# A change to a kernel

A Trainium2 kernel in raw Bass. Each change is traced through the code before it is run; then its result is given, and at the end why.

## The inputs

From the reference program:

~~~python
kernel_name = 'mk_flamingo_gated_d1_seqx_r2_e57c05'
~~~

The reference program's inputs, by name, type and shape:

~~~text
x: float32 [8, 100, 512]
ctx_1024: float32 [8, 722, 512]
mask_BxS2_bk0: bool [8, 722]
g_xattn: float32 [1]
g_ffn: float32 [1]
L0_xattn_Wq: float32 [512, 32]
L0_xattn_bq: float32 [32]
L0_xattn_Wk: float32 [512, 32]
L0_xattn_bk: float32 [32]
L0_xattn_Wv: float32 [512, 32]
L0_xattn_bv: float32 [32]
L0_xattn_Wout: float32 [512, 512]
L0_xattn_bout: float32 [512]
L0_ffn_router_w: float32 [8, 512]
L0_ffn_w13: float32 [8, 512, 2048]
L0_ffn_w2: float32 [8, 1024, 512]
~~~

## The kernel

This version passes the check below. Parts that the changes do not touch are left out, as marked.

~~~python
from contextlib import ExitStack
import concourse.bass as bass
from concourse import mybir
ALU = mybir.AluOpType
ACT = mybir.ActivationFunctionType
F32 = mybir.dt.float32
F32R = mybir.dt.float32r
I32 = mybir.dt.int32
U32 = mybir.dt.uint32
U8 = mybir.dt.uint8
AX = mybir.AxisListType
P = 128
# ... lines 13 to 16 left out
def gated_block(nc, x, xT, ctx_in, mask, smalls, Wout, bout, w13, w2, out):
    NB, SQ, H = x.shape
    SK = ctx_in.shape[3]
    D = 32
    E, NQ, _, UW = w13.shape
    HC = H // P
    QW = UW // HC // 2
    I = NQ * QW
    IC = I // P
    T = NB * SQ
    HK = SK // 2
    KJ = -(-HK // P)
    KT = 2 * KJ
    KP = KJ * P
    VW = 2 * D
    U = 120
    U2 = 2 * U
    CAP = (-(-T // U) + 1) * U
# ... lines 35 to 37 left out
    QC = QW // P
# ... lines 39 to 41 left out
    QR = D + E
# ... lines 43 to 45 left out
    assert CAP == STEPS * U2 and 2 * T > (E + 1) * U and 2 + (2 * T // U + E) // 2 + E // 2 < TILES - 1 and U <= P and U2 <= QW
    mask = mask.bitcast(U8).rearrange("(p n) -> p n", p=P)
    es = ExitStack()
    with es:
        def sem(name):
            return es.enter_context(nc.semaphore(name))
        def sb(stack, name, shape, dt=F32):
            return stack.enter_context(nc.sbuf_tensor(name, shape, dt))
        xn2_d = nc.dram_tensor("xn2_d", [T, H], F32).ap()
        lists_d = nc.dram_tensor("lists_d", [ROWS, 3], I32).ap()
        weights_d = nc.dram_tensor("weights_d", [2 * T, 1], I32).ap()
        out_rows = out.rearrange("b s d -> (b s) d")
        turnA = es.enter_context(nc.psum_tensor("turnA", [P, 1024], F32))
        turnB = es.enter_context(nc.psum_tensor("turnB", [P, 1024], F32))
        kvp = es.enter_context(nc.psum_tensor("kvp", [P, 1024], F32))
        scp = es.enter_context(nc.psum_tensor("scp", [P, 1024], F32))
        outp = turnA[:, 0:512]
        vP = kvp[:, 512:512 + KT * D]
        qr = turnA[0:SQ, 512:512 + VW + E]
        hd = turnA[:, 600:600 + SQ]
        l9 = turnA[0:SQ, 720:720 + E + 1]
# ... lines 67 to 74 stand in the diff
        stage2 = sb(es, "stage2", [P, IC, H])
        w13h = sb(es, "w13h", [P, NQ, HC, 2 * QW], F32R)
        w13l = sb(es, "w13l", [P, NQ, HC, 2 * QW], F32R)
        bounds = sb(es, "bounds", [1, 3], I32)
        task_row = sb(es, "task_row", [1, TILES], I32)
        task_e = sb(es, "task_e", [1, TILES], I32)
        xg = sb(es, "xg", [P, H])
        yw = sb(es, "yw", [P, H])
        ent_next = sb(es, "ent_next", [U, 2, 4], I32)
        ent_now = sb(es, "ent_now", [U, 2, 4], I32)
        ent = sb(es, "ent", [U, 2, 4], I32)
        a = ExitStack()
        NC, NX, NT, N2 = 3, NB, 3, 4
# ... lines 88 to 91 left out
        wsum = sb(a, "wsum", [P, H])
        sm = sb(a, "sm", [P, NSM])
        x2 = [yw[0:SQ, :], xg[0:SQ, :]] + [sb(a, f"x2{i}", [SQ, H])[:] for i in range(N2 - 2)]
        xn2 = sb(a, "xn2", [SQ, NB, H])
        pick = sb(a, "pick", [SQ, NB, P])
        p_num = sb(a, "p_num", [SQ, P])
        ints = pick[:, NB - 1, :].bitcast(I32)
# ... lines 99 to 127 left out
        empty = pick[0:LP, 1:3, :].rearrange("p b n -> p (b n)")[:, 0:ROWS // LP * 3].bitcast(I32).rearrange("p (r t) -> p r t", t=3)
# ... lines 129 to 140 left out
        rs2 = [sb(a, f"rs2{i}", [SQ, 3]) for i in range(2)]
# ... lines 142 to 155 left out
        w2h = sb(es, "w2h", [P, IC, H], F32R)
        w2l = sb(es, "w2l", [P, IC, H], F32R)
        xTh = sb(es, "xTh", [P, HC, U2], F32R)
        xTl = sb(es, "xTl", [P, HC, U2], F32R)
        sg = [sb(es, f"sg{i}", [P, QW]) for i in range(2)]
        h_t = sb(es, "h_t", [P, NQ, QW])
        xg_b = sb(es, "xg_b", [U, H])
        yw_b = sb(es, "yw_b", [U, H])
        hTh = sb(es, "hTh", [P, IC, U2], F32R)
        hTl = sb(es, "hTl", [P, IC, U2], F32R)
        xg_k = [xg[0:U, :], xg_b[:]]
        yw_k = [yw[0:U, :], yw_b[:]]
        names = """x_in0 x_in1 x_in2 x_in3 x_in4 x_in5 x_in6 x_in7 xT_in0 xT_in1 xT_in2 ctx_in0 ctx_in1 ctx_in2 small_in wout_in bout_in mask_in
        lists_set lists_put0 lists_put1 out_put0 out_put1 out_put2 out_put3 xn2_put weights_put lists_sent
        ident_made ones_made inv_made sel_made zero_made iotas_made empty_made mask_made emask_made tanh_done
        wmean_done wqr_made brow_made wout_added wsum_done wsum_made wsum_turned wsumT_copied wrw_done pick_made wx9_made
# ... lines 172 to 178 stand in the diff
        cnt_done nt_ready cum_done cums_made tabs_made table_done rows_read tiles_ready""".split()
        S = {n: sem(n) for n in names}
        names2 = """st13_0 st13_1 st13_2 st13_3 st2_0 st2_1
        w_hi w_lo gu_done silu_done h_done ht_done hh_done hl_done y_half y_done y_ready
        list_in first_in weight_in0 weight_in1 gathered0 gathered1 yw_free ent_kept ent_copied y_added last_added xg_turned xh_done xl_done""".split()
        S.update({n: sem(n) for n in names2})
        block = es.enter_context(nc.Block())
        ROUNDS = range(-1, NB + 3)
        def live(b):
            return 0 <= b < NB
        def ring(name, n, b):
            return S[f"{name}{b % n}"], 16 * (b // n + 1)
        def unit_of(weights, unit):
            gate_up, down = weights
            if unit < 2 * NQ:
                q, r = unit // 2, unit % 2
                rows = slice(r * HC // 2, (r + 1) * HC // 2)
                return gate_up[:, q, rows, :]
# ... lines 197 to 202 left out
        def _(sp):
            def load_x(b):
                sp.dma_start(xn2[:, b, :], x[b]).then_inc(S[f"x_in{b % NX}"], 16)
# ... lines 206 to 239 left out
            for u in range(2):
                sp.dma_start(stage2[:, u * IC // 2:(u + 1) * IC // 2, :], w2[0, u].rearrange("p (c n) -> p c n", n=H)
# ... lines 242 to 244 left out
            def weights_of(t):
# ... lines 246 to 250 left out
                def half(u):
                    sp.wait_ge(S["w_lo"], t * W_UNITS - 1 + u)
                    sp.dma_start(stage2[:, u * IC // 2:(u + 1) * IC // 2, :],
                                 w2[bass.ds(e, 1), u].rearrange("o p (c n) -> p (o c) n", n=H)
# ... lines 255 to 272 left out
        def _(pe):
            def query(b):
                pe.wait_ge(*ring("xT_in", NT, b))
                if b >= 4:
                    pe.wait_ge(S["lg_made"], b - 2)
                for c in range(HC):
                    mm = pe.matmul(qr, xT_t[b % NT][:, c, :], wqr[:, c, :], start=(c == 0), stop=(c == HC - 1))
                mm.then_inc(S["q_done"], 1)
# ... lines 281 to 285 left out
            def project(b):
                pe.wait_ge(*ring("ctx_in", NC, b))
                for c in range(HC):
                    for strip in range(4):
                        half = strip % 2
                        o = (O_K if strip < 2 else O_V) + c * D
                        mm = pe.matmul(kvp[strip * D:(strip + 1) * D, 0:HK], sm[:, o:o + D],
                                       ctx_t[b % NC][:, c, half * HK:(half + 1) * HK], start=(c == 0), stop=(c == HC - 1))
                mm.then_inc(S["proj_done"], 1)
            def turn_prob(b):
# ... lines 296 to 298 left out
                for half in range(2):
                    for j in range(KJ):
                        o = half * 512 + j * SQ
                        mm = pe.transpose(turnB[:, o:o + SQ], prob[b % 2][:, half, j * P:(j + 1) * P], ident[0:SQ, 0:SQ])
                mm.then_inc(S["prob_turned"], 1)
            def turn_values(b):
                pe.wait_ge(S["qT_copied"], b + 1)
                pe.wait_ge(S["kv_copied"], b + 1)
                if b == 0:
                    pe.wait_ge(S["zero_made"], 1)
                for j in range(KJ):
                    mm = pe.transpose(vP[:, j * VW:(j + 1) * VW], kv[b % 2][VW:2 * VW, j * P:(j + 1) * P], ident[VW:2 * VW, VW:2 * VW])
                mm.then_inc(S["v_turned"], 1)
            def scores(b):
                for half in range(2):
                    rows = slice(half * D, (half + 1) * D)
                    mm = pe.matmul(scp[0:SQ, half * 512:half * 512 + HK], qT[b % 2][rows, :], kv[b % 2][rows, 0:HK], start=True, stop=True)
                mm.then_inc(S["scores_done"], 1)
            def heads(b):
# ... lines 318 to 321 left out
                if b >= 1:
                    pe.wait_ge(S["lg_made"], b)
                for j in range(KJ):
                    for half in range(2):
                        mm = pe.matmul(hd[half * VW:(half + 1) * VW, :], vn[b % 2][:, 2 * j + half, :], probT[:, half * KJ + j, :],
                                       start=(j == 0), stop=(j == KJ - 1))
                mm.then_inc(S["head_done"], 1)
            def ranks(b):
                pe.wait_ge(S["both_made"], b + 1)
                pe.wait_ge(S["taken_made"], b + 1)
                pe.matmul(rank, tri[:], both[:], start=True, stop=False)
                pe.matmul(rank, ones[0:SQ, 0:SQ], taken[:, b, :], start=False, stop=True).then_inc(S["rank_done"], 1)
            def outputs(b):
                pe.wait_ge(S["head_copied"], b + 1)
                pe.matmul(l9, headT[:], wx9[:], start=True, stop=True).then_inc(S["low_done"], 1)
                if b >= 1:
                    pe.wait_ge(S["x2_ready"], b)
                pe.matmul(outp[0:SQ, :], headT[:], wsum[:], start=True, stop=True).then_inc(S["out_done"], 1)
# ... lines 340 to 350 stand in the diff
                pe.wait_ge(S["bout_in"], 16)
                pe.wait_ge(S["brow_made"], 3)
                pe.matmul(outp, sel, stage2[:, HC, :], start=True, stop=False)
                pe.matmul(outp, brow, bout_r, start=False, stop=True).then_inc(S["wsum_done"], 1)
            def turn_weights():
                pe.wait_ge(S["wsum_made"], 1)
                for c in range(HC):
                    mm = pe.transpose(outp[:, c * P:(c + 1) * P], wsum[:, c * P:(c + 1) * P], ident[:])
                mm.then_inc(S["wsum_turned"], 1)
            def route_weights():
# ... lines 361 to 363 left out
                for c in range(HC):
                    mm = pe.matmul(small8[:, 0:E], wsumT[:, c, :], wqr[:, c, VW:VW + E], start=(c == 0), stop=(c == HC - 1))
                mm.then_inc(S["wrw_done"], 1)
            pe.wait_ge(S["inv_made"], 1)
            pe.wait_ge(S["small_in"], 16)
            for c in range(HC):
                mm = pe.matmul(small8, inv_h, sm[:, c * QR:(c + 1) * QR], start=(c == 0), stop=(c == HC - 1))
            mm.then_inc(S["wmean_done"], 1)
# ... lines 372 to 375 left out
            for i in range(-1, NB):
                if live(i):
# ... lines 378 to 380 left out
                if live(i - 1):
# ... lines 382 to 384 left out
                if live(i + 1):
# ... lines 386 to 388 left out
                if live(i):
# ... lines 390 to 393 left out
                if live(i - 1):
                    heads(i - 1)
                if live(i + 1):
# ... lines 397 to 399 left out
                if live(i - 2):
                    ranks(i - 2)
                if live(i - 1) and i != 1:
                    outputs(i - 1)
            for b in range(3):
                pick_rows(b, range(HC))
            turn_prob(NB - 1)
            pick_rows(3, range(HC // 2))
            heads(NB - 1)
            ranks(NB - 2)
            pick_rows(3, range(HC // 2, HC))
            outputs(NB - 1)
            pick_rows(4, range(HC))
            ranks(NB - 1)
            pe.matmul(count, taken[:, NB - 1, :], ones[0:SQ, 0:1], start=True, stop=False)
            pe.matmul(count, both[:], ones[0:SQ, 0:1], start=False, stop=True).then_inc(S["cnt_done"], 1)
            pick_rows(5, range(HC))
            pick_rows(6, range(HC))
# ... lines 418 to 424 stand in the diff
            def turn_x(t, k, step=1):
                pe.wait_ge(S[f"gathered{k}"], 16 * t)
# ... lines 427 to 434 stand in the diff
                terms = ((xTh, w13h), (xTl, w13h), (xTh, w13l))
# ... lines 436 to 441 stand in the diff
            def turn_h(t, q):
                if q == 0:
                    pe.wait_ge(S["y_ready"], 2 * t + 2)
                pe.wait_ge(S["h_done"], 8 * t + 2 * q + 10)
                pe.wait_ge(S["hl_done"], 8 * t + 8 + max(2 * q - 2, 0))
                for j in range(QC):
                    o = (q % 2) * 512 + j * U
                    mm = pe.transpose(kvp[:, o:o + U], h_t[0:U, q, j * P:(j + 1) * P], ident[0:U, 0:U])
                mm.then_inc(S["ht_done"], 2)
            def down(t, q):
                if q == 0:
                    pe.wait_ge(S["y_ready"], 2 * t + 2)
                if q % 2 == 0:
                    pe.wait_ge(S["w_lo"], t * W_UNITS + 2 * NQ + 1 + q // 2)
                pe.wait_ge(S["hl_done"], 8 * t + 2 * q + 10)
                terms = ((hTh, w2h), (hTl, w2h), (hTh, w2l))
                for j in range(q * QC, (q + 1) * QC):
                    for i, (hp, wp) in enumerate(terms):
                        mm = pe.matmul(scp[0:U, 512:512 + H], hp[:, j, 0:U], wp[:, j, :],
                                       start=(j == 0 and i == 0), stop=(j == IC - 1 and i == 2))
                if q == NQ // 2 - 1:
                    mm.then_inc(S["y_half"], 1)
# ... lines 464 to 470 stand in the diff
                turn_h(t, 1)
                gate_up(t, 3)
                down(t, 0)
                turn_h(t, 2)
                turn_h(t, 3)
                turn_x(t + 1, 0, 1 if pair_next else 2)
                down(t, 1)
                if pair_next:
                    pe.wait_ge(S["hl_done"], 8 * t + 14)
                    turn_x(t + 1, 1)
                down(t, 2)
                down(t, 3)
            def gate_up_pair(t, r):
                if r == 0:
                    pe.wait_ge(S["xl_done"], 2 * t + 2)
                pe.wait_ge(S["h_done"], 8 * t + r + 5)
                q, j = r // 2, r % 2
                bank = (turnA, turnB)[r // 2 % 2][:, j * 512:(j + 1) * 512]
                terms = ((w13h, xTh), (w13h, xTl), (w13l, xTh))
                for part in range(2):
                    cols = slice(part * QW + j * P, part * QW + (j + 1) * P)
                    for c in range(HC):
                        if part == 0 and j == 0 and c % (HC // 2) == 0:
                            pe.wait_ge(S["w_lo"], t * W_UNITS + 2 * q + c // (HC // 2) + 1)
                        for i, (wp, xp) in enumerate(terms):
                            mm = pe.matmul(bank[:, part * U2:(part + 1) * U2], wp[:, q, c, cols], xp[:, c, :],
                                           start=(c == 0 and i == 0), stop=(c == HC - 1 and i == 2))
                mm.then_inc(S["gu_done"], 1)
            def down_pair(t, u):
# ... lines 500 to 503 left out
                for k in range(2):
                    for j in range(u * IC // 2, (u + 1) * IC // 2):
                        if k == 0:
                            pe.wait_ge(S["hl_done"], 8 * t + j + 9)
                        for i, (hp, wp) in enumerate(terms):
                            mm = pe.matmul((scp, kvp)[k][0:U, 512:512 + H], hp[:, j, k * U:(k + 1) * U], wp[:, j, :],
                                           start=(j == 0 and i == 0), stop=(j == IC - 1 and i == 2))
                    if u == 1:
                        mm.then_inc(S["y_done"], 1)
                if u == 0:
                    mm.then_inc(S["y_half"], 1)
# ... lines 515 to 530 left out
        def _(act):
# ... lines 532 to 536 left out
            def softmax_exp(b):
# ... lines 538 to 541 left out
                act.activation(prob[b % 2][:, :, 0:HK], scp[0:SQ].rearrange("p (a n) -> p a n", a=2)[:, :, 0:HK], ACT.Exp, bias=sig[:, 2:3], scale=sig[:, 1:2]
                               ).then_inc(S["exp_done"], 1)
            def copy_kv(b):
                act.wait_ge(S["proj_done"], b + 1)
                if b >= 2:
                    act.wait_ge(S["scores_done"], b - 1)
                act.activation(kv[b % 2][:, 0:HK], kvp[:, 0:HK], ACT.Identity, bias=sm[:, O_KVB:O_KVB + 1]
                               ).then_inc(S["kv_copied"], 1)
            def copy_probT(b):
                act.wait_ge(S["prob_turned"], b + 1)
                if b >= 1:
                    act.wait_ge(S["head_done"], b)
                act.activation(probT[:].rearrange("p (a k) s -> p a (k s)", a=2),
                               turnB[:].rearrange("p (a n) -> p a n", a=2)[:, :, 0:KJ * SQ], ACT.Copy
# ... lines 556 to 563 stand in the diff
                act.wait_ge(S["x2_ready"], b + 1)
                act.dma_start(out[b], x2[b % N2]).then_inc(S[f"out_put{b % N2}"], 16)
            def logit_exp(b):
                act.wait_ge(S["nlmax_done"], b + 1)
                act.activation(e8[:, b, :], ltop[b % 2][:], ACT.Exp, bias=rs2[b % 2][:, 2:3], scale=rs2[b % 2][:, 0:1], accum_out=e8s[:, b:b + 1]
                               ).then_inc(S["lexp_done"], 1)
            def copy_head(b):
                act.wait_ge(S["head_done"], b + 1)
                if b >= 1:
                    act.wait_ge(S["out_done"], b)
                act.activation(headT[:], hd, ACT.Copy).then_inc(S["head_copied"], 1)
            def copy_qT(b):
                act.wait_ge(S["q_turned"], b + 1)
                act.activation(qT[b % 2][:], qTp, ACT.Copy, scale=float(H) ** -0.5).then_inc(S["qT_copied"], 1)
            def scale_weights():
                act.wait_ge(S["wsum_done"], 1)
                act.wait_ge(S["tanh_done"], 1)
                act.activation(wsum[:], outp, ACT.Copy, scale=g_t[:, 0:1]).then_inc(S["wsum_made"], 1)
            def copy_turned_weights():
                act.wait_ge(S["wsum_turned"], 1)
                act.activation(yw[:], outp, ACT.Copy).then_inc(S["wsumT_copied"], 1)
            def split_hi(e, unit, last):
# ... lines 586 to 597 left out
                act.activation(dst, src, ACT.Copy).then_inc(S["w_hi"], 1)
            for i in range(-1, NB):
                if live(i - 1):
                    softmax_exp(i - 1)
                if live(i):
                    copy_kv(i)
                if live(i - 1):
# ... lines 605 to 609 left out
                if live(i - 1):
                    copy_head(i - 1)
                if live(i + 1):
# ... lines 613 to 617 left out
                if live(i - 2):
                    store_x2(i - 2)
                    normalise2(i - 2)
                    logit_exp(i - 2)
            softmax_exp(NB - 1)
            copy_probT(NB - 1)
            split_hi(0, 3, None)
            copy_head(NB - 1)
            store_x2(NB - 2)
            normalise2(NB - 2)
            logit_exp(NB - 2)
            for unit in (4, 5, 6):
# ... lines 630 to 637 stand in the diff
                               ).then_inc(S["xh_done"], step)
            def silu(t, q):
                act.wait_ge(S["gu_done"], 8 * t + 2 * q + 2)
                act.wait_ge(S["h_done"], 8 * t + (7, 8, 10, 12)[q])
                region = (turnA, turnB)[q // 2][0:U, (q % 2) * 512:(q % 2) * 512 + QW]
                act.activation(sg[q % 2][0:U, :], region, ACT.Silu).then_inc(S["silu_done"], 2)
            def h_hi(t, q):
                act.wait_ge(S["ht_done"], 8 * t + 2 * q + 10)
                act.wait_ge(S["y_done"], 2 * t + 2)
                o = (q % 2) * 512
                act.activation(hTh[:, q * QC:(q + 1) * QC, 0:U], kvp[:, o:o + QC * U].rearrange("p (j s) -> p j s", j=QC), ACT.Copy
                               ).then_inc(S["hh_done"], 2)
            def silu_pair(t, r):
                act.wait_ge(S["gu_done"], 8 * t + r + 1)
                act.wait_ge(S["h_done"], 8 * t + r + 7)
                gate = (turnA, turnB)[r // 2 % 2][:, (r % 2) * 512:(r % 2) * 512 + U2]
                act.activation(sg[r % 2][:, 0:U2], gate, ACT.Silu).then_inc(S["silu_done"], 1)
            def h_hi_pair(t, r):
                act.wait_ge(S["h_done"], 8 * t + r + 9)
                act.wait_ge(S["y_done"], 2 * t + 2)
                act.activation(hTh[:, r, :], h_t[:, r % NQ, 0:U2], ACT.Copy).then_inc(S["hh_done"], 1)
# ... lines 659 to 661 left out
            act.activation(rs2[0][:, 0:1], ident[0:SQ, 0:1], ACT.Silu)
            def y_out(t, k, done, step):
                act.wait_ge(S["y_done"], 2 * t + done)
                act.wait_ge(S["ent_copied"], t + 1)
                act.wait_ge(S["yw_free"], t + 1)
                act.activation(yw_k[k], (scp, kvp)[k][0:U, 512:512 + H], ACT.Copy, scale=ent[:, k, 3:4].bitcast(F32)
# ... lines 668 to 725 left out
            for j in range(N2):
                act.wait_ge(S[f"out_put{j}"], 16 * NB // N2)
# ... lines 728 to 735 left out
        def _(dve):
            dve.memset(inv_h, 1.0 / H).then_inc(S["inv_made"], 1)
# ... lines 738 to 752 left out
            def ln1_stats(b):
                dve.wait_ge(*ring("x_in", NX, b))
                dve.bn_stats(bn1[:], xn2[:, b, :]).then_inc(S["ln1_stat"], 1)
                dve.wait_ge(S["ln1_stat"], b + 1)
                if b >= 2:
                    dve.wait_ge(S["rstd1"], b - 1)
                dve.bn_aggr(ln1[b % 2][:], bn1[:]).then_inc(S["ln1_aggr"], 1)
            def fix_query(b):
                dve.wait_ge(S["q_done"], b + 1)
                dve.wait_ge(S["rstd1"], b + 1)
                if b >= 1:
                    dve.wait_ge(S["q_turned"], b)
                dve.scalar_tensor_tensor(out=qn[:].rearrange("p (r d) -> p r d", r=2), in0=qr[:, 0:VW].rearrange("p (r d) -> p r d", r=2),
                                         scalar=rs1[b % 2][:, 0:1],
                                         in1=sm[0:SQ, O_BQ:O_BQ + D].unsqueeze(1).to_broadcast([SQ, 2, D]),
                                         op0=ALU.mult, op1=ALU.add).then_inc(S["q_fixed"], 1)
                dve.tensor_copy(la[b % 3][:], qr[:, VW:VW + E]).then_inc(S["q_fixed"], 1)
            def make_values(b):
                dve.wait_ge(S["v_turned"], b + 1)
                if b == 0:
                    dve.wait_ge(S["emask_made"], 1)
                    dve.wait_ge(S["zero_made"], 1)
                if b >= 2:
                    dve.wait_ge(S["head_done"], b - 1)
                dve.tensor_tensor(vn[b % 2][:, :, 0:D], vP.rearrange("p (k d) -> p k d", d=D),
                                  emask[:, b, :].unsqueeze(2).to_broadcast([P, KT, D]), ALU.mult).then_inc(S["v_made"], 1)
            def score_stats(b):
                dve.wait_ge(S["scores_done"], b + 1)
                if b >= 1:
                    dve.wait_ge(S["sig_ready"], b)
                for j in range(2):
                    dve.bn_stats(bns[:, j, :], scp[0:SQ, j * 512:j * 512 + HK]).then_inc(S["sstat"], 1)
                dve.wait_ge(S["sstat"], 2 * (b + 1))
                dve.bn_aggr(lns[:], bns[:].rearrange("p a b -> p (a b)")).then_inc(S["s_aggr"], 1)
            def raw_logits(b):
                dve.wait_ge(S["low_done"], b + 1)
                if b >= 1:
                    dve.wait_ge(S["x2_ready"], b)
                dve.reciprocal(gs[:], l9[:, E:E + 1]).then_inc(S["gs_made"], 1)
                dve.wait_ge(S["gs_made"], b + 1)
                dve.scalar_tensor_tensor(out=lg[b % 2][:], in0=l9[:, 0:E], scalar=gs[:, 0:1], in1=la[b % 3][:],
                                         op0=ALU.mult, op1=ALU.add).then_inc(S["lg_made"], 1)
            def choose(b):
                dve.wait_ge(S["lg_made"], b + 1)
                if b >= 2:
                    dve.wait_ge(S["lexp_done"], b - 1)
                    dve.wait_ge(S["nlmax_done"], b - 1)
                dve.max(ltop[b % 2][:], lg[b % 2][:]).then_inc(S["lmax_done"], 1)
                dve.wait_ge(S["lmax_done"], b + 1)
                dve.max_index(pidx[:], ltop[b % 2][:], lg[b % 2][:]).then_inc(S["pidx_done"], 1)
                dve.wait_ge(S["pidx_done"], b + 1)
                if b == 0:
                    dve.wait_ge(S["iotas_made"], 1)
                dve.tensor_tensor(hot[:], e_num.unsqueeze(1).to_broadcast([SQ, 2, E]),
                                  pidx[:, 0:2].unsqueeze(2).to_broadcast([SQ, 2, E]), ALU.is_equal).then_inc(S["hot_made"], 1)
                dve.wait_ge(S["hot_made"], b + 1)
                if b >= 1:
                    dve.wait_ge(S["rank_done"], b)
                    dve.wait_ge(S["pick_set"], b)
                    dve.wait_ge(S["taken_made"], b + 1)
                dve.tensor_tensor(both[:], hot[:, 0, :], hot[:, 1, :], ALU.add).then_inc(S["both_made"], 1)
            def add_attention(b):
                dve.wait_ge(S["out_done"], b + 1)
                if b >= N2:
                    dve.wait_ge(S[f"out_put{b % N2}"], 16 * (b // N2))
# ... lines 818 to 823 stand in the diff
                if b >= 1:
                    dve.wait_ge(S["nmean2"], b)
                dve.bn_aggr(ln2[:], bn2[:]).then_inc(S["ln2_aggr"], 1)
            def make_places(b):
                dve.wait_ge(S["rank_done"], b + 1)
                for k in range(2):
                    dve.tensor_tensor_reduce(out=hr[:, k, :], in0=rank, in1=hot[:, k, :], scale=1.0,
                                             scalar=0.0, op0=ALU.mult, op1=ALU.add, accum_out=place_f[:, k:k + 1]
                                             ).then_inc(S["hr_done"], 1)
                dve.wait_ge(S["hr_done"], 2 * (b + 1))
                dve.tensor_copy(place[:, b, :], place_f[:]).then_inc(S["place_made"], 1)
            def set_pick(b):
                if b == 1:
                    dve.wait_ge(S["lists_set"], 16)
                dve.scalar_tensor_tensor(out=pick[:, b, :], in0=p_num[:], scalar=rank[:, 0:1], in1=both[:, 0:1].to_broadcast([SQ, P]),
                                         op0=ALU.is_equal, op1=ALU.mult).then_inc(S["pick_set"], 1)
            def make_weights():
                dve.wait_ge(S["lexp_done"], NB)
# ... lines 842 to 851 left out
            def split_lo(e, unit):
                dve.wait_ge(S["w_hi"], e * W_UNITS + unit + 1)
                lo, raw, hi = (unit_of(w, unit) for w in ((w13l, w2l), (stage13, stage2), (w13h, w2h)))
                dve.tensor_tensor(lo, raw, hi.bitcast(F32), ALU.subtract).then_inc(S["w_lo"], 1)
# ... lines 856 to 862 left out
            def copy_low_weights():
                dve.wait_ge(S["wrw_done"], 1)
                dve.wait_ge(S["pick_made"], 3)
                dve.tensor_copy(wx9[:, 0:E], small8[:, 0:E]).then_inc(S["wx9_made"], 1)
            dve.wait_ge(S["wmean_done"], 1)
            dve.wait_ge(S["small_in"], 16)
            raw = sm[:, 0:HC * QR].rearrange("p (c n) -> p c n", c=HC)
            for r in range(2):
                dve.tensor_tensor(wqr[:, :, r * D:(r + 1) * D], raw[:, :, 0:D], small8[:, 0:D].unsqueeze(1).to_broadcast([P, HC, D]),
                                  ALU.subtract).then_inc(S["wqr_made"], 1)
# ... lines 873 to 906 stand in the diff
            set_pick(NB - 2)
# ... lines 908 to 913 stand in the diff
                                  ).then_inc(S["nt_ready"], 1)
            dve.wait_ge(S["nt_ready"], 2)
            dve.tensor_tensor(nt[:, 2:3], nt[:, 0:1], nt[:, 1:2], ALU.subtract).then_inc(S["nt_ready"], 1)
            make_places(NB - 1)
            set_pick(NB - 1)
            dve.wait_ge(S["cum_done"], 1)
            dve.tensor_scalar(cums[:, 0:4], scp[0:E, 0:4], 1.0, None, ALU.add).then_inc(S["cums_made"], 1)
            dve.wait_ge(S["cums_made"], 1)
            dve.tensor_tensor(cums[:, 4:5], cums[:, 1:2], scp[0:E, 2:3], ALU.add).then_inc(S["cums_made"], 1)
            dve.tensor_tensor(cums[:, 5:6], cums[:, 0:1], nt[:, 1:2], ALU.add).then_inc(S["cums_made"], 1)
# ... lines 924 to 957 left out
            def x_lo(t, k, step=1):
                dve.wait_ge(S["xh_done"], 2 * t + k + 1)
                cols = slice(k * U, (k + 1) * U)
                dve.tensor_tensor(xTl[:, :, cols], (scp, kvp)[k][:, 0:HC * U].rearrange("p (c s) -> p c s", c=HC),
                                  xTh[:, :, cols].bitcast(F32), ALU.subtract).then_inc(S["xl_done"], step)
            def h_mul(t, q):
# ... lines 964 to 967 left out
                region = (turnA, turnB)[q // 2][0:U, (q % 2) * 512 + QW:(q % 2) * 512 + 2 * QW]
                dve.tensor_tensor(h_t[0:U, q, :], region, sg[q % 2][0:U, :], ALU.mult).then_inc(S["h_done"], 2)
            def h_lo(t, q):
                dve.wait_ge(S["hh_done"], 8 * t + 2 * q + 2)
                o = (q % 2) * 512
                part = slice(q * QC, (q + 1) * QC)
                dve.tensor_tensor(hTl[:, part, 0:U], kvp[:, o:o + QC * U].rearrange("p (j s) -> p j s", j=QC),
                                  hTh[:, part, 0:U].bitcast(F32), ALU.subtract).then_inc(S["hl_done"], 2)
            def h_mul_pair(t, r):
# ... lines 977 to 980 left out
                up = (turnA, turnB)[r // 2 % 2][:, (r % 2) * 512 + U2:(r % 2) * 512 + 2 * U2]
                dve.tensor_tensor(h_t[:, r % NQ, 0:U2], up, sg[r % 2][:, 0:U2], ALU.mult).then_inc(S["h_done"], 1)
            def h_lo_pair(t, r):
                dve.wait_ge(S["hh_done"], 8 * t + r + 1)
                dve.tensor_tensor(hTl[:, r, :], h_t[:, r % NQ, 0:U2], hTh[:, r, :].bitcast(F32), ALU.subtract).then_inc(S["hl_done"], 1)
# ... lines 986 to 1023 left out
            def pair(t):
                for r in range(2 * NQ):
                    h_mul_pair(t, r)
                    if r > 0:
                        h_lo_pair(t, r - 1)
                    if 0 < r < 2 * NQ - 1:
                        split_lo(t + 1, r - 1)
                h_lo_pair(t, 2 * NQ - 1)
                for unit in range(2 * NQ - 2, 2 * NQ):
                    split_lo(t + 1, unit)
                x_lo(t + 1, 0)
# ... lines 1035 to 1043 stand in the diff
            first_single()
            pairs_end, tasks_end = task_ends(dve)
            with dve.Fori(1, pairs_end) as t:
                pair(t)
            with dve.Fori(pairs_end, tasks_end) as t:
                single(t)
        @block.gpsimd
        def _(pool):
            steps = [0]
            def link(ins):
                steps[0] += 1
                ins.then_inc(S["pool_w"], 1)
                pool.wait_ge(S["pool_w"], steps[0])
            link(pool.memset(ident[:], 0.0))
            pool.affine_select(out=ident[:], in_=ident[:], compare_op=ALU.not_equal, fill=1.0, base=0,
                               pattern=[[-1, P]], channel_multiplier=1).then_inc(S["ident_made"], 1)
            for n, v in enumerate((-0.5, 0.5, -1.0)):
# ... lines 1061 to 1066 stand in the diff
                pool.tensor_tensor(rs1[b % 2][:], ve[:, 0:1], half[:, 0:1], ALU.pow).then_inc(S["rstd1"], 1)
            def norm2(b):
                r = rs2[b % 2]
                pool.wait_ge(S["ln2_aggr"], b + 1)
                if b >= 2:
                    pool.wait_ge(S["xn2_ready"], b - 1)
                    pool.wait_ge(S["lexp_done"], b - 1)
                link(pool.tensor_scalar(ve[:, 1:2], ln2[:, 1:2], LN_EPS, None, ALU.add))
                pool.tensor_tensor(r[:, 0:1], ve[:, 1:2], half[:, 0:1], ALU.pow).then_inc(S["rstd2"], 1)
                pool.wait_ge(S["rstd2"], b + 1)
                pool.tensor_scalar(r[:, 1:2], ln2[:, 0:1], r[:, 0:1], -1.0, ALU.mult, ALU.mult).then_inc(S["nmean2"], 1)
                pool.wait_ge(S["lmax_done"], b + 1)
                pool.tensor_scalar(r[:, 2:3], ltop[b % 2][:, 0:1], r[:, 0:1], -1.0, ALU.mult, ALU.mult).then_inc(S["nlmax_done"], 1)
            def sigma(b):
                pool.wait_ge(S["s_aggr"], b + 1)
                if b >= 1:
                    pool.wait_ge(S["exp_done"], b)
                link(pool.tensor_tensor(sig[:, 0:1], lns[:, 1:2], half[:, 1:2], ALU.pow))
                link(pool.tensor_scalar(sig[:, 3:4], sig[:, 0:1], (SK / (SK - 1)) ** 0.5, SIGMA_EPS, ALU.mult, ALU.add))
                link(pool.tensor_tensor(sig[:, 1:2], sig[:, 3:4], half[:, 2:3], ALU.pow))
                pool.tensor_scalar(sig[:, 2:3], lns[:, 0:1], sig[:, 1:2], -1.0, ALU.mult, ALU.mult).then_inc(S["sig_ready"], 1)
# ... lines 1088 to 1100 left out
                if b >= 2:
                    pool.wait_ge(S["head_done"], b - 1)
                pool.tensor_copy(vn[b % 2][:, :, D:D + 1], emask[:, b, :].unsqueeze(2)).then_inc(S["vsum_set"], 1)
            norm1(0)
            for j in range(2):
                link(pool.memset(kv[j][:, HK:KP], 0.0))
                link(pool.memset(prob[j][:, :, HK:KP], 0.0))
                link(pool.memset(vn[j][:, :, D:VW], 0.0))
            pool.memset(headT[:], 0.0).then_inc(S["zero_made"], 1)
            pool.wait_ge(S["mask_in"], 16)
            pool.tensor_scalar(mask_f, mask_u[:], MASK_TERM, None, ALU.mult).then_inc(S["mask_made"], 1)
# ... lines 1112 to 1129 stand in the diff
                    link(pool.memset(before8[:], 1.0))
                    link(pool.affine_select(out=before8[:], in_=before8[:], compare_op=ALU.is_gt, fill=0.0, base=0,
                                            pattern=[[1, E + 1]], channel_multiplier=-1))
                    link(pool.iota(tok[:], [[SQ, NB]], base=0, channel_multiplier=1))
                    for k in range(2):
                        for n in (0, 2):
                            link(pool.tensor_copy(entry[:, :, k, n], tok[:]))
                        link(pool.tensor_scalar(entry[:, :, k, 1], tok[:], 2.0, float(k), ALU.mult, ALU.add))
                    link(pool.iota(ints, [[1, P]], base=0, channel_multiplier=0))
                    link(pool.tensor_copy(p_num[:], ints))
                    link(pool.memset(taken[:, 0, :], 0.0))
                    pool.tensor_scalar(taken[0:1, 0, :], e_num[0:1, :], float(CAP), None, ALU.mult).then_inc(S["taken_made"], 1)
                    steps_int = ints[0:E, 0:2 * STEPS].rearrange("p (k n) -> p k n", k=2)
                    link(pool.iota(steps_int, [[U, 2], [U2, STEPS]], base=0, channel_multiplier=CAP))
                    link(pool.tensor_copy(steps_num[:], steps_int))
                    link(pool.tensor_scalar(steps_num[0:1], steps_num[0:1], float(U), None, ALU.add))
# ... lines 1146 to 1152 left out
            norm2(NB - 2)
            scatter(NB - 2)
            norm2(NB - 1)
# ... lines 1156 to 1181 left out
            def add_unit(n, k, done):
                hold(S["y_ready"], 2 * n + 1 + k)
                pool.indirect_dma_start(out_rows, bass.IndirectOffsetOnAxis(ent[:, k, 0:1], 0), yw_k[k], None,
                                        bounds_check=T - 1, oob_is_err=False, compute_op=ALU.add
                                        ).then_inc(S[done], 16)
# ... lines 1187 to 1195 left out
            pool.dma_start(ent[:, 0, 0:3], lists_d[0:U, :]).then_inc(S["first_in"], 16)
# ... lines 1197 to 1206 left out
            for j in range(N2):
                pool.wait_ge(S[f"out_put{j}"], 16 * NB // N2)
# ... lines 1209 to 1269 left out
~~~

## The check

Each version is built for the chip and then run in the instruction-level simulator with its race detector on. The run must end, and the outputs must be finite and agree with the reference within bounds. A version can fail by a data race, a semaphore race, a deadlock, NaN or inf, wrong values, a read of memory that it has not written, or a refusal by the build. The simulator fills memory that was never written with NaN and refuses most reads of bytes that still belong to an earlier tile.

## Change 1, to the kernel above

~~~diff
--- before.py
+++ after.py
@@ -67,8 +67,8 @@
         small8 = turnA[:, 740:740 + QR]
         qTp = kvp[0:VW, 800:800 + SQ]
         rank = turnB[0:SQ, 900:900 + E]
-        rows0 = kvp[:, 512:1024]
-        count = kvp[0:E, 0:1]
+        rows0 = [kvp[:, o:o + 2 * P].rearrange("p (c s) -> p c s", c=2)[:, :, 0:U] for o in (512, 0)]
+        count = turnA[0:E, 790:791]
         ident = sb(es, "ident", [P, P])
         ones = sb(es, "ones", [P, P])
         stage13 = sb(es, "stage13", [P, NQ, HC, 2 * QW])
@@ -172,7 +172,7 @@
         ln1_stat ln1_aggr rstd1 q_done q_scaled q_fixed q_turned qT_copied
         proj_done kv_copied v_turned v_made vsum_set scores_done sstat s_aggr sig_ready exp_done
         prob_turned probT_copied head_done head_copied low_done gs_made lg_made out_done x2_ready
-        ln2_stat ln2_aggr rstd2 nmean2 nlmax_done xn2_ready lexp_done
+        ln2_stat ln2_aggr rstd2 nmean2 nlmax_done xn2_half xn2_ready lexp_done
         lmax_done pidx_done hot_made both_made taken_made rank_done hr_done place_made pick_set rows_picked
         wgt_sum wgt_eps wgt_rec weight_made
         pool_w pool_held
@@ -340,11 +340,15 @@
             def pick_rows(b, chunks):
                 if b == 0:
                     pe.wait_ge(S["v_made"], NB)
+                    pe.wait_ge(S["kv_copied"], NB)
                 pe.wait_ge(S["pick_set"], b + 1)
-                pe.wait_ge(S["xn2_ready"], b + 1)
+                if b < NB - 1 or chunks[0] > 0:
+                    pe.wait_ge(S["xn2_ready"], b + 1)
+                else:
+                    pe.wait_ge(S["xn2_half"], 1)
                 for c in chunks:
-                    mm = pe.matmul(rows0[:, c * P:c * P + U], xn2[:, b, c * P:(c + 1) * P], pick[:, b, 0:U],
-                                   start=(b == 0 and c == 0), stop=(b == NB - 1 and c == HC - 1))
+                    mm = pe.matmul(rows0[c // 2][:, c % 2, :], xn2[:, b, c * P:(c + 1) * P], pick[:, b, 0:U],
+                                   start=(b == 0 and c % 2 == 0), stop=(b == NB - 1 and c % 2 == 1))
                 return mm
             def sum_weights():
                 pe.wait_ge(S["wout_added"], 3)
@@ -418,7 +422,8 @@
             pe.wait_ge(S["nt_ready"], 3)
             pe.matmul(scp[0:E, 0:2], before8[:, 0:E], nt[:, 1:3], start=True, stop=True)
             pe.matmul(scp[0:E, 2:4], ones[0:E, 0:E], nt[:, 1:3], start=True, stop=True).then_inc(S["cum_done"], 1)
-            pick_rows(NB - 1, range(HC)).then_inc(S["rows_picked"], 1)
+            pick_rows(NB - 1, range(HC // 2)).then_inc(S["rows_picked"], 1)
+            pick_rows(NB - 1, range(HC // 2, HC)).then_inc(S["rows_picked"], 1)
             pe.wait_ge(S["tabs_made"], 10)
             pe.matmul(scp[0:1, 64:64 + TILES], ones[0:E, 0:1], tabs[:, 5, :], start=True, stop=True)
             pe.matmul(scp[0:1, 128:128 + TILES], e_col[:], tabs[:, 6, :], start=True, stop=True).then_inc(S["table_done"], 1)
@@ -427,8 +432,8 @@
                 for c in range(HC):
                     mm = pe.transpose((scp, kvp)[k][:, c * U:(c + 1) * U], xg_k[k][:, c * P:(c + 1) * P], ident[0:U, 0:U])
                 mm.then_inc(S["xg_turned"], step)
-            def gate_up(t, q):
-                if q == 0:
+            def gate_up(t, q, by_half=False):
+                if q == 0 and not by_half:
                     pe.wait_ge(S["xl_done"], 2 * t + 2)
                 pe.wait_ge(S["h_done"], 8 * t + q + 5)
                 region = (turnA, turnB)[q // 2][0:U, (q % 2) * 512:(q % 2) * 512 + 2 * QW]
@@ -436,6 +441,8 @@
                 for c in range(HC):
                     if c % (HC // 2) == 0:
                         pe.wait_ge(S["w_lo"], t * W_UNITS + 2 * q + c // (HC // 2) + 1)
+                        if by_half:
+                            pe.wait_ge(S["xl_done"], 1 + c // (HC // 2))
                     for i, (xp, wp) in enumerate(terms):
                         mm = pe.matmul(region, xp[:, c, 0:U], wp[:, q, c, :], start=(c == 0 and i == 0), stop=(c == HC - 1 and i == 2))
                 mm.then_inc(S["gu_done"], 2)
@@ -464,7 +471,7 @@
                 if q == NQ - 1:
                     mm.then_inc(S["y_done"], 2)
             def single(t, pair_next):
-                gate_up(t, 0)
+                gate_up(t, 0, pair_next)
                 gate_up(t, 1)
                 gate_up(t, 2)
                 turn_h(t, 0)
@@ -556,8 +563,14 @@
                                ).then_inc(S["probT_copied"], 1)
             def normalise2(b):
                 act.wait_ge(S["nmean2"], b + 1)
-                act.activation(xn2[:, b, :], x2[b % N2], ACT.Identity, bias=rs2[b % 2][:, 1:2], scale=rs2[b % 2][:, 0:1]
-                               ).then_inc(S["xn2_ready"], 1)
+                if b < NB - 1:
+                    act.activation(xn2[:, b, :], x2[b % N2], ACT.Identity, bias=rs2[b % 2][:, 1:2], scale=rs2[b % 2][:, 0:1]
+                                   ).then_inc(S["xn2_ready"], 1)
+                else:
+                    for n, done in enumerate(("xn2_half", "xn2_ready")):
+                        part = slice(n * H // 2, (n + 1) * H // 2)
+                        act.activation(xn2[:, b, part], x2[b % N2][:, part], ACT.Identity, bias=rs2[b % 2][:, 1:2], scale=rs2[b % 2][:, 0:1]
+                                       ).then_inc(S[done], 1)
                 act.wait_ge(S["xn2_ready"], b + 1)
                 act.dma_start(xn2_d[b * SQ:(b + 1) * SQ, :], xn2[:, b, :]).then_inc(S["xn2_put"], 16)
             def store_x2(b):
@@ -630,8 +643,9 @@
                 split_hi(0, unit, None)
             normalise2(NB - 1)
             def first_x_hi():
-                act.wait_ge(S["rows_picked"], 1)
-                act.activation(xTh[:, :, 0:U], rows0.rearrange("p (c s) -> p c s", c=HC)[:, :, 0:U], ACT.Copy).then_inc(S["xh_done"], 2)
+                for n in range(2):
+                    act.wait_ge(S["rows_picked"], n + 1)
+                    act.activation(xTh[:, 2 * n:2 * n + 2, 0:U], rows0[n], ACT.Copy).then_inc(S["xh_done"], 1)
             def x_hi(t, k, step=1):
                 act.wait_ge(S["xg_turned"], 2 * t + k + 1)
                 act.activation(xTh[:, :, k * U:(k + 1) * U], (scp, kvp)[k][:, 0:HC * U].rearrange("p (c s) -> p c s", c=HC), ACT.Copy
@@ -818,6 +832,7 @@
                     dve.wait_ge(S["xn2_ready"], b - N2 + 1)
                 dve.scalar_tensor_tensor(out=x2[b % N2], in0=outp[0:SQ, :], scalar=gs[:, 0:1], in1=xn2[:, b, :],
                                          op0=ALU.mult, op1=ALU.add).then_inc(S["x2_ready"], 1)
+            def ln2_stats(b):
                 dve.wait_ge(S["x2_ready"], b + 1)
                 dve.bn_stats(bn2[:], x2[b % N2]).then_inc(S["ln2_stat"], 1)
                 dve.wait_ge(S["ln2_stat"], b + 1)
@@ -873,34 +888,47 @@
             dve.tensor_tensor(wqr[:, :, VW:VW + E], raw[:, :, D:QR], small8[:, D:QR].unsqueeze(1).to_broadcast([P, HC, E]),
                               ALU.subtract).then_inc(S["wqr_made"], 1)
             ln1_stats(0)
-            for i in range(-1, NB):
-                if i == 2:
-                    copy_low_weights()
-                    raw_logits(0)
-                if live(i - 2):
-                    choose(i - 2)
-                    add_attention(i - 2)
+            for i in range(-1, 2):
                 if i == 1:
                     add_wout()
+                    ln1_stats(i + 2)
+                fix_query(i + 1)
+                if live(i):
+                    make_values(i)
+                if i < 1:
+                    ln1_stats(i + 2)
+                if live(i):
+                    score_stats(i)
+            copy_low_weights()
+            raw_logits(0)
+            fix_query(3)
+            make_values(2)
+            choose(0)
+            add_attention(0)
+            score_stats(2)
+            ln2_stats(0)
+            ln1_stats(4)
+            make_places(0)
+            set_pick(0)
+            raw_logits(1)
+            for i in range(3, NB):
+                choose(i - 2)
+                add_attention(i - 2)
+                ln2_stats(i - 2)
                 if i >= NB - 2:
                     split_lo(0, i - NB + 2)
-                if live(i + 2) and i >= 1:
+                if live(i + 2):
                     ln1_stats(i + 2)
                 if live(i + 1):
                     fix_query(i + 1)
-                if live(i):
-                    make_values(i)
-                if live(i + 2) and i < 1:
-                    ln1_stats(i + 2)
-                if live(i):
-                    score_stats(i)
-                if live(i - 2):
-                    make_places(i - 2)
-                    set_pick(i - 2)
-                if live(i - 1) and i != 1:
-                    raw_logits(i - 1)
+                make_values(i)
+                score_stats(i)
+                make_places(i - 2)
+                set_pick(i - 2)
+                raw_logits(i - 1)
             choose(NB - 2)
             add_attention(NB - 2)
+            ln2_stats(NB - 2)
             for unit in (2, 3):
                 split_lo(0, unit)
             make_places(NB - 2)
@@ -908,6 +936,7 @@
             raw_logits(NB - 1)
             choose(NB - 1)
             add_attention(NB - 1)
+            ln2_stats(NB - 1)
             dve.wait_ge(S["cnt_done"], 1)
             for n in range(2):
                 dve.tensor_scalar(fill[:, n, :], steps_num[:, n, :], count, None, ALU.is_lt, ALU.add, accum_out=nt[:, n:n + 1]
@@ -1035,9 +1064,10 @@
                 x_lo(t + 1, 1)
                 for unit in range(2 * NQ, W_UNITS):
                     split_lo(t + 1, unit)
-            dve.wait_ge(S["xh_done"], 2)
-            dve.tensor_tensor(xTl[:, :, 0:U], rows0.rearrange("p (c s) -> p c s", c=HC)[:, :, 0:U], xTh[:, :, 0:U].bitcast(F32), ALU.subtract
-                              ).then_inc(S["xl_done"], 2)
+            for n in range(2):
+                part = slice(2 * n, 2 * n + 2)
+                dve.wait_ge(S["xh_done"], n + 1)
+                dve.tensor_tensor(xTl[:, part, 0:U], rows0[n], xTh[:, part, 0:U].bitcast(F32), ALU.subtract).then_inc(S["xl_done"], 1)
             read_table()
             make_weights()
             dve.wait_ge(S["lists_sent"], 1)
@@ -1061,6 +1091,8 @@
                 link(pool.memset(half[:, n:n + 1], v))
             def norm1(b):
                 pool.wait_ge(S["ln1_aggr"], b + 1)
+                if b >= 1:
+                    pool.wait_ge(S["rstd1"], b)
                 if b >= 2:
                     pool.wait_ge(S["q_fixed"], 2 * (b - 1))
                 link(pool.tensor_scalar(ve[:, 0:1], ln1[b % 2][:, 1:2], LN_EPS, None, ALU.add))
@@ -1112,18 +1144,24 @@
             for i in range(-1, NB):
                 if live(i - 2):
                     count_taken(i - 2)
+                if live(i - 2) and i > 2:
                     norm2(i - 2)
                 if live(i):
                     mark_sums(i)
+                if i in (0, 2):
+                    sigma(i)
+                if i == 2:
+                    norm2(0)
                 if live(i + 2):
                     norm1(i + 2)
-                if live(i):
+                if live(i) and i not in (0, 2):
                     sigma(i)
                 if live(i - 2):
                     scatter(i - 2)
                 if i == -1:
                     link(pool.memset(empty, 0))
                     pool.memset(empty[:, :, 0:1], NO_TOKEN).then_inc(S["empty_made"], 1)
+                if i == 1:
                     link(pool.memset(tri[:], 1.0))
                     link(pool.affine_select(out=tri[:], in_=tri[:], compare_op=ALU.is_gt, fill=0.0, base=0,
                                             pattern=[[1, SQ]], channel_multiplier=-1))
~~~

### Trace

1. Hunks in order.
- `rows0` becomes two views: `kvp[:, 512:768]` and `kvp[:, 0:256]`, each as 2 chunks of P, cut to U=120. `count` moves from `kvp[0:E, 0:1]` to `turnA[0:E, 790:791]`.
- A semaphore `xn2_half` is added.
- `pick_rows` gets a `kv_copied` wait, a half wait for the last batch, new targets and new start/stop flags.
- The last `pick_rows` is split into two calls, giving two `rows_picked` increments.
- `gate_up` gets `by_half`; `single` passes `pair_next` for it.
- `normalise2` is split for the last batch; `first_x_hi` is split into two increments of 1.
- `add_attention` loses its statistics to `ln2_stats`.
- The vector loop is unrolled and reordered; the low part of x is split in two.
- Pool: `norm1` gets a `rstd1` wait, `norm2(0)` and `sigma` are moved, and the `tri` block goes under `if i == 1`.

2. Sizes. The names x_in0..7 and `pick_rows(6, ...)` before the last call give NB=8. `outp` is 512 wide and `scp[..., 512:512 + H]` ends at 1024, so H=512 and HC=4. `range(HC // 2, HC)` is chunks 2 and 3. Chunk c goes to `rows0[c // 2][:, c % 2, :]`, so chunks 0,1 sit in kvp columns 512..767 and 2,3 in columns 0..255. A bank is 512 fp32 values: these are two banks.

3. Do the start flags lose data? `start=(b == 0 and c % 2 == 0)`: at b=0, c=0 clears the bits of the upper bank, and c=1 finds clear bits and overwrites. c=2 clears the lower bank, c=3 overwrites. The output has 128 partitions (lhsT is xn2's 128 columns), so all quadrants are covered. Later batches find set bits and add. The PSUM page of the Trainium skill allows a first flag on only the first matmul in the bank with disjoint columns. Any other start matmul in kvp between would clear them: `project` writes kvp 0:HK and is over by then; `transpose` in `turn_values` writes `vP` (upper), also over; `qTp` at 800, `turn_query(NB-1)` earlier. `count` formerly started in kvp's lower bank, and would have cleared chunks 2,3; it has moved to turnA. That move closes the question.

4. Who else uses turnA's upper bank when `count` is written? `count` is column 790 of turnA, partitions 0..E-1. `qr` is 512:512+64+E, `hd` 600.., `l9` 720..720+E+1, `small8` 740:740+QR, QR=32+E. With E=8, `small8` spans 740..779, `l9` 720..728. Column 790 is free. The first of the two `cnt_done` matmuls is `start=True`, clearing bits only; the data of l9 stays. But a bank collision matters: does the vector engine read `l9` of batch 7 while PE writes `count`? PE order: `outputs(NB-1)`, `pick_rows(4)`, `ranks(NB-1)`, then count. `ranks(NB-1)` waits `both_made >= NB`, made by `choose(NB-1)`, which follows `raw_logits(NB-1)` and waits `lg_made`. So the l9 reads are complete. `hd` of batch 7 was read by `copy_head(NB-1)`, and `outputs(NB-1)` waits `head_copied`. Ordered.

5. Does a later write reach turnA while vector reads `count`? `fill` reads `count` after `cnt_done`; the reads increment `nt_ready`, and PE waits `nt_ready >= 3` before `cum_done`. `gate_up(0,0)` writes turnA columns 0:512 first, the other bank, and comes after. Meanwhile `add_attention(NB-1)` reads `outp`, bank 0 of turnA, a different bank. `fill` takes `count` as a scalar pointer in PSUM partitions 0..E-1, as before. Legal as formerly.

6. kvp lower bank before b=0. `pick_rows(0)` waits `v_made >= NB` and `kv_copied >= NB`. `copy_kv(7)` reads kvp[:, 0:HK] and increments `kv_copied`; so the lower bank's read is complete. `qTp` read by `copy_qT(7)`, `qT_copied`, was waited on in `turn_values`. `vP` read ends with `v_made`. Closed by those two waits.

7. Half wait. `if b < NB - 1 or chunks[0] > 0`: for `range(0,2)` `chunks[0]` is 0, so PE waits `xn2_half >= 1`; for `range(2,4)` it waits `xn2_ready >= 8`. In `normalise2(7)`, n=0 writes columns 0:256 (chunks 0,1) incrementing `xn2_half`; n=1 columns 256:512 incrementing `xn2_ready`. Activations on one engine complete in order (strict FIFO), and the DMA waits `xn2_ready >= 8`. Does that cover the first half? The PSUM page of the skill gives ScalarE a strict FIFO queue; the second activation's completion follows the first's. A race detector that counts only semaphores would still see the same engine's in-order completion; passing code such as `mm.then_inc` on the last of many relies on the same for PE. For ACT, other waits are of this kind too: `q_fixed` counts 2 per batch with monotone increments. The printed code leaves the detector's rule for ACT open, so this is a small residue.

8. `rows_picked`: first call, chunks 0,1, increments 1; second, 2. `first_x_hi` n=0 waits 1, reads kvp upper bank while PE writes chunks 2,3 in the lower bank: different banks, no collision. Then n=1 waits 2. The split x_lo: n waits `xh_done >= n+1`, reads `rows0[n]` after ACT's read of the same bank. ACT's n=1 reads the lower bank while vector n=0 reads the upper. `rows0[n]` is [P,2,120], xTh part likewise. Only one PSUM input; xTh is SBUF. Totals: xh_done 2, xl_done 2, as before.

9. `by_half`: `gate_up(t, 0, pair_next)` waits `xl_done >= 1 + c//2` with no t in it, so it is right only for t=0. `pair_next` is presumably true only for the first single (its call is left out: `first_single()` is named on vector, and later singles follow pairs and have no pair after). In `single`, `turn_x(t + 1, 0, 1 if pair_next else 2)` agrees: pairs follow only task 0, since the loop order is first single, pairs, singles. Chunks 0,1 read xTh/xTl parts 0; `xl_done >= 1` covers both since the lo follows the hi. Then 2. Closed by the loop order. The kvp writes of `turn_h(t,0)` wait `h_done >= 10`, after gate_up, whose c=2 waited xl_done 2, so the x reads are done.

10. Vector reorder. Original per i: choose/add_attention(i-2), ln1_stats(i+2), fix_query(i+1), make_values(i), score_stats(i), places, pick, raw_logits(i-1). New i=-1: fix_query(0), ln1_stats(1). i=0: fix_query(1), make_values(0), ln1_stats(2), score_stats(0). i=1: add_wout, ln1_stats(3), fix_query(2), make_values(1), score_stats(1). i=2: copy_low_weights, raw_logits(0), fix_query(3), make_values(2), choose(0), add_attention(0), score_stats(2), ln2_stats(0), ln1_stats(4), places(0), pick(0), raw_logits(1). From i=3 the order is unchanged, ending at i=7 with raw_logits(6). Every batch 0..7 is covered: fix_query up to 7, ln1_stats up to 7 (i=5).

11. Cycles at i=2? Pool at i=2: count_taken(0), mark_sums(2), sigma(2), norm2(0), norm1(4), scatter(0). sigma(2) needs `s_aggr` 3 (score_stats(2)) and `exp_done` 2. norm2(0) needs `ln2_aggr` 1 and `lmax_done` 1; both are raised on vector at i=2. norm1(4) needs ln1_aggr 5 (ln1_stats(4)), `rstd1 >= 4` (norm1(3)) and `q_fixed >= 6`, that is fix_query(2). Vector fix_query(3) needs `rstd1` 4, norm1(3) at Pool i=1. Vector ln1_stats(4) waits `rstd1 >= 3`. count_taken(0) needs `both_made`-like conditions from choose(0), its lines left out. choose(0) needs `lg_made` 1, `iotas_made`. PE: score_stats(2) needs `scores_done` 3; scores(2) needs kv_copied and qT_copied, while ACT at i=2 runs softmax_exp(1) then copy_kv(2). No return edge into choose(0): `heads(1)` waits `lg_made >= 1`, met earlier by raw_logits(0). add_attention(0) needs `out_done` 1; PE skips outputs(0) in the loop's `i != 1`, the placing of it being left out, at 383 or so.

12. mark_sums(2) waits `head_done >= 1`: heads(0) on PE, i=1, needs `vsum_set`, `v_made`, earlier. Fine. PE turn/queries: `query(4)` waits `lg_made >= 2`, raw_logits(1); raw_logits(1) waits `low_done` 2 and `x2_ready` 1. PE reaches query(4) at i=3; outputs(1) is at i=2. Consistent. Does outputs(1) at i=2 on PE follow ranks(0), which waits `both_made` and `taken_made`? `ranks(i-2)` at i=2 waits `taken_made >= 1`.

13. Now the `tri` block. Its first printed half sits under `if i == -1`: `empty_made` only; under `if i == 1` come tri, before8, tok, entry, `link(pool.iota(ints...))`, p_num, taken, steps. `ints = pick[:, NB-1, :]`. `empty` lies in pick[:, 1:3]. Users: `rank` needs tri at ranks(0), PE i=2; its waits are `both_made` and `taken_made`, where `taken_made >= 1` follows tri on Pool through `link`. count_taken(0) at Pool i=2 is later than i=1. `taken[0:1,0,:]` reads `e_num`; whose making (`iotas_made`) falls in left-out lines 1146-1152 or elsewhere. choose(0) waits `iotas_made`; it needs Pool to reach it. If it is in the i==1 block, it is before i=2. Pool at i=1 must finish before: mark_sums(1), norm1(3), sigma(1), scatter none. sigma(1) waits s_aggr 2, exp_done 1: ACT softmax_exp(0). Satisfied with vector i=1. Then the tri block makes no outside wait. set_pick(0) reads p_num after ranks(0). Closed by `taken_made`.

14. before8: later users only. `ve` in norm1: the new `rstd1 >= b` wait orders the reuse of `ve[:,0:1]` with the preceding pow. norm2 uses `ve[:,1:2]`; norm2(0) before norm1(4) touches other columns. norm2's order for `ve[:,1:2]`: nmean2 intermediate waits on rstd2. Good. `ln2` reuse: ln2_stats(b) waits `nmean2 >= b`; Pool nmean2 before nlmax. `bn2` reuse: stats(b) after aggr(b-1) on vector; `ln2_aggr` waited by nothing on vector but `nmean2` comes after the write to bn2, not before.

15. Is that bn2 overwrite new? bn_stats(1) writes bn2 after bn_aggr(0), same engine, in between other waits; `choose(1)` waits `rank_done 1`; `gs_made`, `lg_made` waits on later vector instructions drain in order. No change of order there except add_attention split, whose body is consecutive from i=3. `score_stats(2)` between add_attention(0) and ln2_stats(0) touches bns, lns: waits `sig_ready >= 2`, Pool sigma(1), done at Pool i=1. Good.

16. `gs` hazard: add_attention(0) reads gs; raw_logits(1) waits `x2_ready >= 1`. add_attention(0) reads gs under `gs_made` 1. `la[b % 3]`: fix_query(3) writes la[0], while raw_logits(0) reads la[0] before it: now raw_logits(0) comes first. At i=3 fix_query(4) writes la[1] after raw_logits(1). Order is kept; is it waited? fix_query(3) waits `q_done 4`; query order on vector itself is in order. Same as before (raw_logits(0) stood before choose and fix_query(3)), except that choose(0)'s `lg_made` wait formerly stood between and now follows fix_query(3). A write-after-read on one strict-FIFO engine: the vector page says a next op starts only after the pipe drains, so the read is over. fix_query(3) first waits q_turned >= 3 and others, giving no lg_made link.

17. `kvp` upper bank around i=2: make_values(2) reads vP before choose(0) now; its wait is `v_turned >= 3`, and turn_values(2) needs qT_copied 3, needing qn from fix_query(2). `head_done >= 1`. No choose(0) dependence on PE at that point as long as ranks(0), at PE's i=2 near the end, follows turn_values(2). It does by position: ranks is last-but-one.

18. Weighing: no fault is found. The riskiest access is chunks 2,3 in kvp's lower bank, closed by the added `kv_copied >= NB` wait and `count`'s move. Residue: left-out Pool and PE lines, and the la[0] and first-half ACT orders, which rest on in-order engines. The forecast is a pass.

Verdict before the run: it passes the check (chance of passing: 77 in 100).

### Result

The version failed with a data race.

~~~text
RaceCondition: Single-core race (core 0)
WRITE(la0) without proper synchronization with prior op READ(la0) which is DVE instruction #42, but this WRITE is only synchronized with DVE instructions through #41.
Prior Instruction I-2063 : DVE TensorScalarPtr wait:S[gs_made]>=1 out=[dt.float32@lg0_set:[[8, 100], [1, 8]]] in=[dt.float32@turnA_set+720:[[1024, 100], [1, 8]], dt.float32@gs_set:[[1, 100], [1, 1]], dt.float32@la0_set:[[8, 100], [1, 8]]] op0=AluOpType.mult reverse0=False op1=AluOpType.add reverse1=False apply_transpose=False is_tensor_scalar_addr=False is_scalar_tensor_tensor=True is_tensor_tensor_scan=False negate_second_output=False  update:S[lg_made]++1
Current Instruction I-2068 : DVE TensorCopy out=[dt.float32@la0_set:[[8, 100], [1, 8]]] in=[dt.float32@turnA_set+576:[[1024, 100], [1, 8]]]  update:S[q_fixed]++1
~~~

## Trying a fix

Step 16 names this pair and wrongly clears it on queue order. The current WRITE(la0) is I-2068, the copy into `la[b % 3]` in `fix_query(3)`; the prior READ(la0) is I-2063, vector instruction #42, the one in `raw_logits(0)` that raises `lg_made`. `fix_query(3)` reaches its copy knowing completions only through #41. Before the change, `choose(0)` stood between them and its `lg_made` wait covered #42; the new order puts `fix_query(3)` and `make_values(2)` ahead of `choose(0)`. A repair must make the copy for batch b wait for the read of batch b-3, which is `lg_made` at b-2. Placed in `fix_query`, the wait protects every reuse and keeps the new order. In the same unrolled block, `bns` and `lns` are covered by `sig_ready`, `gs` by `x2_ready`, and `bn1` by `rstd1`.

~~~diff
--- before.py
+++ after.py
@@ -781,4 +781,6 @@
                                          in1=sm[0:SQ, O_BQ:O_BQ + D].unsqueeze(1).to_broadcast([SQ, 2, D]),
                                          op0=ALU.mult, op1=ALU.add).then_inc(S["q_fixed"], 1)
+                if b >= 3:
+                    dve.wait_ge(S["lg_made"], b - 2)
                 dve.tensor_copy(la[b % 3][:], qr[:, VW:VW + E]).then_inc(S["q_fixed"], 1)
             def make_values(b):
~~~

For b=3 the copy waits for count 1, raised by #42 itself; for b=4 to 7 it waits for counts 2 to 5, all issued earlier on the vector engine. The wait therefore cannot add a cycle, and each later `lg_made` increment follows it. No count or space changes. The remaining risk is a second race that the first hid, in the moved Pool work or the half-bank reads, some of whose neighbours are left out. A pass is likely. Chance of passing: 82 in 100.

The patched version passed the check.

The run confirms that the added wait removes the race and that no second fault shows in the check; the patched version was not run on a chip. The patch cures the fault and keeps the new order of the vector work. From b=4 on it adds no order, since `choose(b - 3)` has already waited for the same count. A single wait between `raw_logits(0)` and `fix_query(3)` would order the one exposed pair.

## Why change 1 failed

The deciding rule comes from the message: program order on the vector engine is not synchronization, so a write must also follow a wait or an explicit drain that covers the earlier read.

Chip harm is unsettled: the stale values measured on the Trainium skill's VectorE page are those of reads after writes, while this pair is a write after a read, and the `qn` instruction also stands between the two.

The trace in hindsight. Step 16 found the exact pair and even noted "no lg_made link". It then closed on "a next op starts only after the pipe drains, so the read is over". That page adds that a next op that is not held starts earlier, and the kernel itself puts waits between same-engine vector instructions, as with `gs_made` in `raw_logits`. The step had itself said that the wait on `lg_made` "now follows fix_query(3)"; that should have decided the forecast.

Step 15 also leaned on draining "in order" for `bn2`. Its conclusion holds for a better reason: `choose(1)` waits for `lg_made` 2, set by `raw_logits(1)`, which the vector engine issues after `bn_aggr` of batch 0.

The ACT residue of step 7 is untouched by the repair and still stands in the patched version, so the check accepts it. The example that the step gives for ACT is wrong, though: `q_fixed` is raised by vector instructions in `fix_query`.

To carry over. When a reorder moves a block past the next write of a buffer, list the waits inside the moved block and check that some wait before that write still covers the last read, even when both run on VectorE. The wait may be on the reader's own semaphore or on one that is raised only after the read is done.
